# A change to a kernel

A Trainium2 kernel in Tile for eight cores. Each change is traced through the code before it is run; then its result is given, and at the end why.

## The inputs

From the reference program:

~~~python
kernel_name = 'mk_xattn_ffn_d1_seqx_r2_27e98e'
~~~

The reference program's inputs, by name, type and shape, before any split over the cores:

~~~text
x: bfloat16 [1, 4096, 512]
ctx_1024: bfloat16 [1, 3202, 512]
L0_xattn_Wq: bfloat16 [512, 512]
L0_xattn_bq: bfloat16 [512]
L0_xattn_Wk: bfloat16 [512, 512]
L0_xattn_bk: bfloat16 [512]
L0_xattn_Wv: bfloat16 [512, 512]
L0_xattn_bv: bfloat16 [512]
L0_xattn_Wo: bfloat16 [512, 512]
L0_xattn_bo: bfloat16 [512]
L0_ffn_W_experts: bfloat16 [8, 512, 512]
L0_ffn_b_experts: bfloat16 [8, 512]
L0_ffn_W_router: bfloat16 [8, 512]
L0_ffn_b_router: bfloat16 [8]
~~~

## The kernel

This version passes the check below. Lines that stand in the diff are not repeated here, as marked.

~~~python
import numpy as np
import concourse.bass as bass
from concourse import mybir
BF = mybir.dt.bfloat16
F32 = mybir.dt.float32
AF = mybir.ActivationFunctionType
OP = mybir.AluOpType
PSUM = bass.MemoryType.PSUM
D = 512
NK = 4
H = 16
E = 32
HG = 4
S = 3202
SH = 384
REP = S - 8 * SH
NX = REP - 128
NB = 4
SCALE = 1.0 / float(np.sqrt(E))
EPS = 1e-5
# ... lines 21 to 26 stand in the diff
        "L0_ffn_W_experts": (("core_a", "core_b", "hbm"), None, None),
    }
def _consts():
    ident = np.eye(128, dtype=np.float32)
    m2 = np.zeros((128, HG, H), np.float32)
    for p in range(128):
        for g in range(HG):
            m2[p, g, 4 * g + p // 32] = 1.0
    c1 = np.concatenate([ident, m2.reshape(128, 64)], axis=1)
    vm = np.zeros((32, 512), np.float32)
    for r in range(32):
        vm[r, 32 * (r // 2):32 * (r // 2) + 32] = 1.0
# ... lines 39 to 49 stand in the diff
    ctx = ins["ctx_1024"]
# ... lines 51 to 91 stand in the diff
        nc.sync.dma_start(out=xb[:], in_=x[0].rearrange("(t p) d -> p t d", p=128))
        wo_t = cst.tile([128, NK, D], BF, name="wo_t")
        nc.sync.dma_start(out=wo_t[:], in_=ins["L0_xattn_Wo"].rearrange("(k p) o -> p k o", p=128))
        bo_r = cst.tile([1, D], BF, name="bo_r")
        nc.sync.dma_start(out=bo_r[:], in_=ins["L0_xattn_bo"].rearrange("(a o) -> a o", a=1))
        wr = cst.tile([8, D], BF, name="wr")
        nc.sync.dma_start(out=wr[:], in_=ins["L0_ffn_W_router"][:, :])
        br_r = cst.tile([1, NEXP], BF, name="br_r")
        nc.sync.dma_start(out=br_r[:], in_=ins["L0_ffn_b_router"].rearrange("(a o) -> a o", a=1))
# ... lines 101 to 125 stand in the diff
        kbd = big.tile([128, 2, HG, 32], BF, name="kbd")
        vbd = big.tile([32, 2, D], BF, name="vbd")
        pex = big.tile([32, NB, 128], BF, name="pex")
# ... lines 129 to 241 stand in the diff
                quartets = []
                for b in range(NB):
                    for pair in range(2):
                        for gl in range(2):
                            for q in range(6):
                                quartets.append((b, pair, (gl, q)))
                        if pair == 0:
                            quartets.append((b, None, None))
                units = [(m, i) for m in range(len(quartets)) for i in range(4)]
                groups = [units[k:k + GROUP] for k in range(0, len(units), GROUP)]
                acc = {}
                state = {"g": 0}
                miscq = []
                def later(delay, fn):
# ... lines 256 to 265 stand in the diff
                        return 24, c
                    return 4 * pay[1] + c, 2 * pair + pay[0]
                def emit_extra(hh):
                    t = misc([32, 2, 128])
                    for bb in range(2):
                        for g in range(HG):
                            nc.tensor.matmul(t[:, bb, :], lhsT=kbd[:, hh, g, :], rhs=query(slice(0, 128), 2 * hh + bb, g), start=(bb == 0 and g == 0), stop=(g == HG - 1), skip_group_check=True)
                    nc.scalar.activation(pex[:, 2 * hh:2 * hh + 2, :], t[:], AF.Exp, scale=SCALE)
                def emit_scores(us):
                    s = psr.tile([128, GROUP, 512], F32, name="s", bufs=2)
                    for c in range(4):
                        for j, (m, i) in enumerate(us):
                            rows = slice(32 * i, 32 * i + 32)
                            b = quartets[m][0]
                            kt, g = part(m, c)
                            nc.tensor.matmul(s[:, j, c * 128:(c + 1) * 128], lhsT=KT[rows, b // 2, kt * 128:(kt + 1) * 128], rhs=query(rows, b, g), start=True, stop=True)
                    p = pp.tile([128, GROUP, 512], BF, name="p")
                    k = len(us)
                    nc.scalar.activation(p[:, 0:k, :], s[:, 0:k, :], AF.Exp, scale=SCALE)
                    ph = pp.tile([128, GROUP, 256], BF, name="ph", bufs=6)
                    nc.vector.tensor_tensor(ph[:, 0:k, :], p[:, 0:k, 0:256], p[:, 0:k, 256:512], OP.add)
                    for j, u in enumerate(us):
                        where[u] = (p, ph, j)
                where = {}
                def start_pair(b, pair):
                    a = psr.tile([128, 2, 2, 128], F32, name="acc")
                    acc[(b, pair)] = a
                    for gl in range(2):
                        g = 2 * pair + gl
                        nc.tensor.matmul(a[:, 0, gl, :], lhsT=vbd[:, b // 2, g * 128:(g + 1) * 128], rhs=pex[:, b, :], start=(gl == 0), stop=False, skip_group_check=True)
                        nc.tensor.matmul(a[:, 1, gl, :], lhsT=vmask[:, g * 128:(g + 1) * 128], rhs=pex[:, b, :], start=False, stop=False, skip_group_check=True)
                def emit_pv(m, pair):
                    b = quartets[m][0]
                    a = acc[(b, pair)]
                    whole = quartets[m][1] is None
                    for which in range(2 if whole else 1):
                        for c in (range(2 * pair, 2 * pair + 2) if whole else range(4)):
                            kt, g = part(m, c)
                            for i in range(4):
                                p, _, j = where[(m, i)]
                                nc.tensor.matmul(a[32 * i:32 * i + 32, which, g - 2 * pair, :], lhsT=ones32[:] if which else value(kt, b // 2), rhs=p[:, j, c * 128:(c + 1) * 128], start=False, stop=False, skip_group_check=True)
                def emit_sum(m):
                    b, pair, pay = quartets[m]
                    a = acc[(b, pair)]
                    for c in range(2):
                        for i in range(4):
                            _, ph, j = where[(m, i)]
                            nc.tensor.matmul(a[32 * i:32 * i + 32, 1, pay[0], :], lhsT=ones32[:], rhs=ph[:, j, c * 128:(c + 1) * 128], start=False, stop=(pay == (1, 5) and c == 1), skip_group_check=True)
                attnT = {}
                def finish_pair(b, pair):
                    a = acc.pop((b, pair))
                    if pair == 0:
                        attnT[b] = wk.tile([128, HG, 128], BF, name="attnT")
                    ac = wk.tile([128, 2, 2, 128], F32, name="ac", bufs=1)
                    nc.vector.tensor_copy(ac[:], a[:])
                    rc = wk.tile([128, 2, 128], F32, name="rc", bufs=1)
                    nc.vector.reciprocal(rc[:], ac[:, 1, :, :])
                    nc.vector.tensor_tensor(attnT[b][:, 2 * pair:2 * pair + 2, :], ac[:, 0, :, :], rc[:], OP.mult)
                def ffn_stages(b):
                    st = {}
                    def wo(ks, last):
                        def f():
                            if ks[0] == 0:
                                st["o"] = misc([128, D])
# ... lines 330 to 336 stand in the diff
                                layernorm(x1[:], xn[:])
                                st["x1"], st["xn"] = x1, xn
                        return f
                    def tr():
                        t = misc([128, NK, 128], BF)
                        for k in range(NK):
                            nc.tensor.transpose(t[:, k, :], st["xn"][:, k * 128:(k + 1) * 128], ident)
                        x2 = wk.tile([128, NK, 128], BF, name="x2")
                        nc.vector.tensor_copy(x2[:], t[:])
                        st["x2"] = x2
                    def router():
# ... lines 348 to 354 stand in the diff
                        nc.vector.max(m8[:], lg[:])
                        nm = wk.tile([128, 1], F32, name="nm")
                        nc.vector.tensor_scalar(nm[:], m8[:, 0:1], -1.0, None, OP.mult)
                        st["lg"], st["m8"], st["nm"] = lg, m8, nm
                    def gate():
                        ex = wk.tile([128, NEXP], F32, name="ex")
                        sm = wk.tile([128, 1], F32, name="sm")
                        nc.scalar.activation(ex[:], st["lg"][:], AF.Exp, bias=st["nm"][:], accum_out=sm[:])
                        rsm = wk.tile([128, 1], F32, name="rsm")
                        nc.vector.reciprocal(rsm[:], sm[:])
                        wm = wk.tile([128, NEXP], F32, name="wm")
                        nc.vector.scalar_tensor_tensor(wm[:], st["lg"][:], st["m8"][:, 1:2], ex[:], OP.is_ge, OP.mult)
                        wb = wk.tile([128, NEXP], BF, name="wbb")
                        nc.vector.tensor_scalar(wb[:], wm[:], rsm[:], None, OP.mult)
                        st["w"] = wb
                    def wtr():
                        t = misc([8, 128], BF)
                        nc.tensor.transpose(t[:], st["w"][:], ident)
                        wT = wk.tile([8, 128], BF, name="wT")
                        nc.vector.tensor_copy(wT[:], t[:])
                        st["wT"] = wT
                        st["bc"] = wk.tile([128, NEXP, 128], BF, name="bc", bufs=1)
                        st["xs"] = [None] * NEXP
                    def spread(h):
                        def f():
                            t = misc([128, 4, 128])
                            for e in range(4):
                                nc.tensor.matmul(t[:, e, :], lhsT=sel[:, 4 * h + e, :], rhs=st["wT"][:], start=True, stop=True)
                            nc.vector.tensor_copy(st["bc"][:, 4 * h:4 * h + 4, :], t[:])
                            for e in range(4 * h, 4 * h + 4):
                                xs = cst.tile([128, NK, 128], BF, name=f"xs{e}")
                                nc.vector.tensor_tensor(xs[:], st["x2"][:], st["bc"][:, e, :].unsqueeze(1).to_broadcast([128, NK, 128]), OP.mult)
                                st["xs"][e] = xs
                        return f
                    def moe(e, ks):
                        def f():
                            if e == 0 and ks[0] == 0:
                                st["y"] = misc([128, D])
                                nc.tensor.matmul(st["y"][:], lhsT=st["wT"][:], rhs=be_t[:], start=True, stop=False)
                            for k in ks:
                                nc.tensor.matmul(st["y"][:], lhsT=st["xs"][e][:, k, :], rhs=WA[:, e, k, :], start=False, stop=(e == NEXP - 1 and k == NK - 1))
                            if e == NEXP - 1 and ks[-1] == NK - 1:
                                yb = wk.tile([128, D], BF, name="yb")
                                nc.vector.tensor_tensor(yb[:], st["y"][:], st["x1"][:], OP.add)
                                share(YA[b][:], yb[:], 4 + b, repeat="R p f -> S p R f" if b == NB - 1 else "R p f -> S R p f")
                                nc.sync.dma_start(
                                    out=out[0].rearrange("(r t p) d -> t p r d" if b == NB - 1 else "(r t p) d -> t r p d", r=8, p=128)[b],
                                    in_=YA[b][:])
                        return f
                    d = 0 if b == NB - 1 else 1
                    later(2 * d, wo([0, 1], False))
                    later(d, wo([2, 3], True))
                    later(4 * d, tr)
                    later(2 * d, router)
                    later(2 * d, gate)
                    later(2 * d, wtr)
                    later(d, spread(0))
                    later(d, spread(1))
                    for e in range(NEXP):
                        later(d if e else 2 * d, moe(e, [0, 1]))
                        later(d, moe(e, [2, 3]))
                def w_tr(k):
                    def f():
                        t = misc([128, NK, 128], BF)
                        for o in range(4):
                            nc.tensor.transpose(t[:, o, :], wraw[:, o, k * 128:(k + 1) * 128], ident)
                        nc.vector.tensor_copy(wt_own[:, k, :], t[:].rearrange("p o c -> p (o c)"))
                        if k == NK - 1:
                            share(WA[:], wt_own[:], 3, repeat="R p k o -> S p R k o")
                    return f
                def wr_tr():
                    t = misc([128, NK, NEXP], BF)
# ... lines 427 to 439 stand in the diff
                    b, pair, pay = quartets[m]
                    ready = (4 * m + 3) // GROUP
                    if pay == (0, 0):
                        if pair == 0:
                            tail.append((-1 if b else ready + 1, 0, lambda b=b: start_pair(b, 0)))
                        else:
                            tail += sums
                            sums = []
                            tail.append((0, 0, lambda b=b: finish_pair(b, 0)))
                            tail.append((-1, 0, lambda b=b: start_pair(b, 1)))
                            tail.append((0, 4, lambda m=m - 1: emit_pv(m, 1)))
                    tail.append((ready + LAG, 4, lambda m=m, pair=pair: emit_pv(m, pair or 0)))
                    if pair is not None:
                        sums.append((ready + LAG + 1, 2, lambda m=m: emit_sum(m)))
                        if len(sums) > 2:
                            tail.append(sums.pop(0))
                    if pay == (1, 5) and pair == 1:
                        tail += sums
                        sums = []
                        tail.append((0, 0, lambda b=b: (finish_pair(b, 1), ffn_stages(b))))
                state["hold"] = -1
                def drain(n):
                    cost = 0
                    while tail and cost < 8 and n > state["hold"]:
                        ready, c, fn = tail[0]
                        if ready > n:
                            return cost
                        if ready == -1 and not state.get("waited"):
                            state["hold"] = n + 1
                            state["waited"] = True
                            return cost
                        state["waited"] = False
                        tail.pop(0)
                        fn()
                        cost += c
                    return cost
# ... lines 476 to 481 stand in the diff
                            miscq.pop(0)[1]()
                n = len(groups)
                while tail:
                    state["g"] = n
                    drain(n)
                    n += 1
                while miscq:
                    miscq.pop(0)[1]()
~~~

## The check

Each version is built for the chip and then run in the instruction-level simulator with its race detector on. The run must end, and the outputs must be finite and agree with the reference within bounds. A version can fail by a data race, a semaphore race, a deadlock, NaN or inf, wrong values, a read of memory that it has not written, or a refusal by the build. The simulator fills memory that was never written with NaN and refuses most reads of bytes that still belong to an earlier tile. Tile gives a tile its slot at its first write; tiles of one tag take their slots in the order in which the code first writes them, while other ready work may be reordered; a deadlock over slots is found when the kernel is built. The race detector takes semaphore waits and drains, with what follows from them, as order. Queue order serves between TensorE's matmuls and transposes, except in the row-tile case below; on another engine it does not order a compute instruction's write after an earlier compute instruction's read, whatever the distance. It also counts as data races, when nothing orders them, two engines on one PSUM bank and 32-partition quadrant, reads included; two matmuls from different row tiles of one tiling mode into one bank and quadrant; and two Pool instructions in which different Q7 cores both read or both write the same 16 partitions, the cores being counted from each operand's start partition. A wait on an engine's compute instruction covers its earlier compute instructions. Most reads of SBUF or PSUM bytes last written under another tensor's name are refused, padding included.

## Change 1, to the kernel above

~~~diff
--- before.py
+++ after.py
@@ -21,6 +21,7 @@
 NEXP = 8
 GROUP = 3
 LAG = 2
+WARM = 8
 def input_shard_spec():
     return {
         "x": (None, ("core_a", "core_b", "hbm"), None),
@@ -39,11 +40,11 @@
     sel = np.zeros((8, 8, 128), np.float32)
     for e in range(8):
         sel[e, e, :] = 1.0
-    rep = np.zeros((64, 2, 128), np.float32)
+    rep = np.zeros((64, 128), np.float32)
     for p in range(64):
         for i in range(4):
-            rep[p, p // 32, 32 * i + p % 32] = 1.0
-    return c1, vm, sel.reshape(8, 1024), rep.reshape(64, 256)
+            rep[p, 32 * i + p % 32] = 1.0
+    return c1, vm, sel.reshape(8, 1024), rep
 def kernel(tc, ins, outs):
     nc = tc.nc
     x = ins["x"]
@@ -51,41 +52,39 @@
     out = outs[0]
     ET = mybir.EngineType
     c1_np, vm_np, sel_np, rep_np = _consts()
-    pid = nc.sync.partition_id()
     with tc.tile_pool(name="cst", bufs=1) as cst, \
             tc.tile_pool(name="big", bufs=1) as big, \
             tc.tile_pool(name="pp", bufs=8) as pp, \
             tc.tile_pool(name="wk", bufs=2) as wk:
+        xq = big.tile([128, 4, D], BF, name="xq")
+        xv = x[0].rearrange("(r g i) d -> g r (i d)", g=4, i=4)
+        for g in range(4):
+            (nc.sync if g % 2 else nc.scalar).dma_start(out=xq[32 * g:32 * g + 32].rearrange("p i d -> p (i d)"), in_=xv[g])
+        c1f = cst.tile([128, 192], BF, name="c1f")
+        nc.gpsimd.dma_start(out=c1f[:], in_=nc.inline_tensor(c1_np, name="c1tab")[:])
+        ident = c1f[:, 0:128]
+        pid = nc.sync.partition_id()
         xo = big.tile([128, 4, D], BF, name="xo")
         nc.sync.dma_start(out=xo[:, 0:3, :], in_=ctx[0, bass.ds(pid * SH, SH), :].rearrange("(t p) d -> p t d", p=128))
         wk_t = cst.tile([128, NK, D], BF, name="wk_t")
         nc.scalar.dma_start(out=wk_t[:], in_=ins["L0_xattn_Wk"].rearrange("(k p) o -> p k o", p=128))
-        c1f = cst.tile([128, 192], BF, name="c1f")
-        nc.gpsimd.dma_start(out=c1f[:], in_=nc.inline_tensor(c1_np, name="c1tab")[:])
-        ident = c1f[:, 0:128]
-        xq = big.tile([128, 4, D], BF, name="xq")
-        xv = x[0].rearrange("(r g i) d -> i g r d", g=4, i=4)
-        for i in range(4):
-            for g in range(4):
-                nc.sync.dma_start(out=xq[32 * g:32 * g + 32, i, :], in_=xv[i, g])
-        nc.scalar.dma_start(out=xo[:, 3, :], in_=ctx[0, 8 * SH:8 * SH + 128, :])
+        nc.sync.dma_start(out=xo[:, 3, :], in_=ctx[0, 8 * SH:8 * SH + 128, :])
         xe = big.tile([NX, D], BF, name="xe")
-        nc.scalar.dma_start(out=xe[:], in_=ctx[0, 8 * SH + 128:S, :])
+        nc.sync.dma_start(out=xe[:], in_=ctx[0, 8 * SH + 128:S, :])
+        bk_r = cst.tile([1, D], BF, name="bk_r")
+        nc.gpsimd.dma_start(out=bk_r[:], in_=ins["L0_xattn_bk"].rearrange("(a o) -> a o", a=1))
+        bq16 = cst.tile([16, 4, E], BF, name="bq16")
+        nc.gpsimd.dma_start(out=bq16[:], in_=ins["L0_xattn_bq"].rearrange("(h a e) -> h a e", a=1, e=E).to_broadcast([16, 4, E]))
         wq_t = cst.tile([128, NK, D], BF, name="wq_t")
         nc.scalar.dma_start(out=wq_t[:], in_=ins["L0_xattn_Wq"].rearrange("(k p) o -> p k o", p=128))
-        bk4 = cst.tile([4, 128], BF, name="bk4")
-        nc.gpsimd.dma_start(out=bk4[:], in_=ins["L0_xattn_bk"].rearrange("(g p) -> g p", p=128))
-        bq16 = cst.tile([16, 4, E], BF, name="bq16")
-        for i in range(4):
-            nc.gpsimd.dma_start(out=bq16[:, i, :], in_=ins["L0_xattn_bq"].rearrange("(h e) -> h e", e=E))
+        rept = cst.tile([64, 128], BF, name="rept")
+        nc.gpsimd.dma_start(out=rept[:], in_=nc.inline_tensor(rep_np, name="reptab")[:])
         wv_t = cst.tile([128, NK, D], BF, name="wv_t")
-        nc.scalar.dma_start(out=wv_t[:], in_=ins["L0_xattn_Wv"].rearrange("(k p) o -> p k o", p=128))
+        nc.sync.dma_start(out=wv_t[:], in_=ins["L0_xattn_Wv"].rearrange("(k p) o -> p k o", p=128))
         bvb = cst.tile([128, D], BF, name="bvb")
         nc.gpsimd.dma_start(out=bvb[:], in_=ins["L0_xattn_bv"].rearrange("(a o) -> a o", a=1).to_broadcast([128, D]))
         vmask = cst.tile([32, D], BF, name="vmask")
         nc.gpsimd.dma_start(out=vmask[:], in_=nc.inline_tensor(vm_np, name="vmtab")[:])
-        rept = cst.tile([64, 2, 128], BF, name="rept")
-        nc.gpsimd.dma_start(out=rept[:].rearrange("p a b -> p (a b)"), in_=nc.inline_tensor(rep_np, name="reptab")[:])
         wraw = big.tile([128, NK, D], BF, name="wraw")
         nc.sync.dma_start(out=wraw[:], in_=ins["L0_ffn_W_experts"][0].rearrange("(t p) i -> p t i", p=128))
         xb = big.tile([128, NB, D], BF, name="xb")
@@ -101,25 +100,27 @@
         be_t = cst.tile([8, D], BF, name="be_t")
         nc.sync.dma_start(out=be_t[:], in_=ins["L0_ffn_b_experts"][:, :])
         sel = cst.tile([8, 8, 128], BF, name="sel")
-        nc.gpsimd.dma_start(out=sel[:].rearrange("e a b -> e (a b)"), in_=nc.inline_tensor(sel_np, name="seltab")[:])
+        nc.sync.dma_start(out=sel[:].rearrange("e a b -> e (a b)"), in_=nc.inline_tensor(sel_np, name="seltab")[:])
         ones32 = cst.tile([128, 32], BF, name="ones32")
         nc.vector.memset(ones32[:], 1.0)
-        ones_r = cst.tile([1, 128], BF, name="ones_r")
-        nc.vector.memset(ones_r[:], 1.0)
+        ones_w = cst.tile([1, SH], BF, name="ones_w")
+        nc.vector.memset(ones_w[:], 1.0)
+        ones_r = ones_w[:, 0:128]
         neghalf = cst.tile([128, 1], F32, name="neghalf")
         nc.vector.memset(neghalf[:], -0.5)
         zw = cst.tile([128, 512], BF, name="zw")
         nc.vector.memset(zw[:], 0.0)
         KR = big.tile([64, 8, SH + REP], BF, name="KR")
-        VA = big.tile([128, 8, 5, 64], BF, name="VA")
-        QR = big.tile([128, 8, 2, 4, 32], BF, name="QR")
+        VA = [big.tile([128, 8, 5, E], BF, name=f"VA{h}") for h in range(2)]
+        QR = [big.tile([128, 8, 4, 32], BF, name=f"QR{h}") for h in range(2)]
         WA = big.tile([128, 8, NK, D], BF, name="WA")
         YA = [nc.dram_tensor(f"ya{b}", [8, 128, D], BF) for b in range(NB - 1)]
         YA.append(big.tile([128, 8, D], BF, name="YA3"))
         k_own = big.tile([64, 8, SH + REP], BF, name="k_own")
-        v_own = big.tile([128, 5, D], BF, name="v_own")
-        nc.vector.memset(v_own[:, 4, :], 0.0)
-        q_own = big.tile([128, H, 128], BF, name="q_own")
+        v_own = [big.tile([128, 5, 8 * E], BF, name=f"v_own{h}") for h in range(2)]
+        for h in range(2):
+            nc.vector.memset(v_own[h][:, 4, :], 0.0)
+        q_own = [big.tile([128, 8, 128], BF, name=f"q_own{h}") for h in range(2)]
         wt_own = big.tile([128, NK, D], BF, name="wt_own")
         cT = big.tile([128, NK, SH + REP], BF, name="cT")
         KT = big.tile([128, 2, 25 * 128], BF, name="KT")
@@ -129,113 +130,126 @@
         cex = big.tile([128, NK, 32], BF, name="cex")
         xT = big.tile([128, NK, 4, 128], BF, name="xT")
         wrT = cst.tile([128, NK, NEXP], BF, name="wrT")
-        bkf = cst.tile([128, 4], F32, name="bkf")
         bqf = cst.tile([128, H], F32, name="bqf")
         def layernorm(src, dst):
             st = wk.tile([128, 6], F32, name="st")
             nc.vector.bn_stats(st[:], src)
             mv = wk.tile([128, 2], F32, name="mv")
             nc.vector.bn_aggr(mv[:], st[:])
-            ve = wk.tile([128, 1], F32, name="ve")
-            nc.vector.tensor_scalar(ve[:], mv[:, 1:2], EPS, None, OP.add)
             rs = wk.tile([128, 1], F32, name="rs")
-            nc.gpsimd.tensor_tensor(rs[:], ve[:], neghalf[:], OP.pow)
+            nc.gpsimd.tensor_scalar(rs[:], mv[:, 1:2], EPS, -0.5, OP.add, OP.pow)
             nc.vector.tensor_scalar(dst, src, mv[:, 0:1], rs[:], OP.subtract, OP.mult)
         with tc.collective(
             replica_groups=[list(range(8))],
-            shared_outs=[KR[:], VA[:], QR[:], WA[:]] + [y[:] for y in YA],
-            sems=4 + NB,
+            shared_outs=[KR[:], VA[0][:], VA[1][:], QR[0][:], QR[1][:], WA[:]] + [y[:] for y in YA],
+            sems=7 + NB,
         ) as cc, tc.manual_schedule(engines={ET.PE, ET.Activation}):
             def share(dst, src, sem, **pat):
                 inc = cc.remote_dma_broadcast_einops(dst, src, remote_sem=cc.sems[sem], **pat)
                 cc.wait_inc(cc.sems[sem], inc, acquire=[dst])
-            with tc.tile_pool(name="ps0", bufs=8, space=PSUM) as ps0:
+            def copy(eng, dst, src):
+                if eng == 0:
+                    nc.scalar.activation(dst, src, AF.Copy)
+                else:
+                    nc.vector.tensor_copy(dst, src)
+            def k_matmuls(hh, kp, s, lo, n):
+                for k in range(NK + 1):
+                    for u in range(4):
+                        col = (4 * s + u) * 64 + hh * E
+                        nc.tensor.matmul(
+                            kp[32 * u:32 * u + 32, :],
+                            lhsT=wk_t[:, k, col:col + E] if k < NK else bk_r[:, col:col + E],
+                            rhs=cT[:, k, lo:lo + n] if k < NK else ones_w[:, 0:n], start=(k == 0), stop=(k == NK))
+            def q_heads(hh, c0, n, alloc):
+                qp = alloc([128, n, 128])
+                for c in range(c0, c0 + n):
+                    h = 2 * c + hh
+                    for k in range(NK):
+                        for i in range(4):
+                            nc.tensor.matmul(qp[32 * i:32 * i + 32, c - c0, :], lhsT=wq_t[:, k, h * E:(h + 1) * E], rhs=xT[:, k, i, :], start=(k == 0), stop=(k == NK - 1))
+                bias = bqf[:].rearrange("p (c h) -> p h c", h=2)[:, hh, c0:c0 + n]
+                nc.vector.tensor_tensor(q_own[hh][:, c0:c0 + n, :], qp[:], bias.unsqueeze(2).to_broadcast([128, n, 128]), OP.add)
+            def v_tile(hh, t, alloc):
+                rows = 128 if t < 4 else 32
+                vp = alloc([rows, 8 * E])
+                for k in range(NK):
+                    nc.tensor.matmul(
+                        vp[:].rearrange("p (c e) -> p c e", e=E),
+                        lhsT=cT[:, k, t * 128:(t + 1) * 128] if t < 4 else cex[:, k, :],
+                        rhs=wv_t[:, k, :].rearrange("p (c h e) -> p h c e", h=2, e=E)[:, hh], start=(k == 0), stop=(k == NK - 1))
+                nc.vector.tensor_tensor(
+                    v_own[hh][0:rows, t, :].rearrange("p (c e) -> p c e", e=E), vp[:].rearrange("p (c e) -> p c e", e=E),
+                    bvb[0:rows, :].rearrange("p (c h e) -> p h c e", h=2, e=E)[:, hh], OP.add)
+            def share_k(hh):
+                share(KR[32 * hh:32 * hh + 32], k_own[32 * hh:32 * hh + 32], 4 * hh, rearrange="R p S f -> S p R f")
+            def share_q(hh):
+                share(QR[hh][:].rearrange("p r g q -> p r (g q)"), q_own[hh][:], 4 * hh + 1, rearrange="R p S f -> S p R f")
+            def share_v(hh):
+                share(VA[hh][:], v_own[hh][:], 4 * hh + 2, rearrange="R p t (S f) -> S p R t f")
+            def replicate(hh, r, alloc, eng):
+                n = SH if r < 8 else REP
+                part = slice(32 * hh, 32 * hh + 32)
+                src = KR[part, r, 0:SH] if r < 8 else KR[part, 0, SH:SH + REP]
+                kp = alloc([128, n])
+                nc.tensor.matmul(kp[:], lhsT=rept[part, :], rhs=src, start=True, stop=True)
+                m = min(n, SH) if r < 8 else 128
+                copy(eng, KT[:, hh, r * SH:r * SH + m], kp[:, 0:m])
+                if r == 8:
+                    kex = wk.tile([128, NX], BF, name="kex")
+                    nc.vector.tensor_copy(kex[:], kp[:, 128:REP])
+                    nc.vector.tensor_tensor(
+                        kbd[:, hh].rearrange("p g (h j) -> p g h j", j=NX),
+                        kex[:].unsqueeze(1).unsqueeze(1).to_broadcast([128, HG, H, NX]),
+                        c1f[:, 128:192].rearrange("p (g h) -> p g h", g=HG).unsqueeze(3).to_broadcast([128, HG, H, NX]),
+                        OP.mult)
+            def spread_v(hh):
+                nc.vector.tensor_tensor(
+                    vbd[:, hh].rearrange("p (j d) -> p j d", d=E),
+                    VA[hh][0:32, 0, 4, :].unsqueeze(1).to_broadcast([32, H, E]),
+                    vmask[:].rearrange("p (j d) -> p j d", d=E), OP.mult)
+            with tc.tile_pool(name="ps0", bufs=4, space=PSUM) as ps0:
+                def alloc0(shape, dt=F32):
+                    return ps0.tile(shape, dt, name="ps")
                 scr = wk.tile([128, 1], F32, name="scr")
                 nc.scalar.activation(scr[:], neghalf[:], AF.Exp)
-                wps = ps0.tile([128, 512], F32, name="ps")
-                for i in range(8):
+                wps = alloc0([128, 512])
+                for i in range(WARM):
                     nc.tensor.matmul(wps[:], lhsT=zw[:, 0:128], rhs=zw[:], start=True, stop=True)
-                def transpose_rows(src, rows, col, dst):
-                    tp = ps0.tile([128, NK, 128], BF, name="ps")
+                def transpose_rows(src, rows, dst, eng):
+                    tp = alloc0([128, NK, 128], BF)
                     for k in range(NK):
                         nc.tensor.transpose(tp[:, k, 0:rows], src[:, k * 128:(k + 1) * 128], ident[0:rows, 0:rows])
-                    nc.vector.tensor_copy(dst[:, :, col:col + rows], tp[:, :, 0:rows])
-                for t in range(3):
-                    transpose_rows(xo[:, t, :], 128, t * 128, cT)
-                transpose_rows(xo[:, 3, :], 128, SH, cT)
-                transpose_rows(xe[:], NX, SH + 128, cT)
-                tp = ps0.tile([128, 4], BF, name="ps")
-                nc.tensor.transpose(tp[:], bk4[:], ident[0:4, 0:4])
-                nc.vector.tensor_copy(bkf[:], tp[:])
-                for s in range(4):
-                    for lo, n in ((0, SH), (SH, REP)):
-                        kp = ps0.tile([128, n], F32, name="ps")
-                        for k in range(NK):
-                            for u in range(2):
-                                nc.tensor.matmul(kp[64 * u:64 * u + 64, :], lhsT=wk_t[:, k, (2 * s + u) * 64:(2 * s + u + 1) * 64], rhs=cT[:, k, lo:lo + n], start=(k == 0), stop=(k == NK - 1))
-                        for u in range(2):
-                            rows = slice(64 * u, 64 * u + 64)
-                            if u == 0:
-                                nc.scalar.activation(k_own[:, 2 * s + u, lo:lo + n], kp[rows, :], AF.Identity, bias=bkf[rows, s:s + 1])
-                            else:
-                                nc.vector.tensor_scalar(k_own[:, 2 * s + u, lo:lo + n], kp[rows, :], bkf[rows, s:s + 1], None, OP.add)
-                share(KR[:], k_own[:], 0, rearrange="R p S f -> S p R f")
+                    copy(eng, dst, tp[:, :, 0:rows])
+                for t in range(4):
+                    transpose_rows(xo[:, t, :], 128, cT[:, :, t * 128:(t + 1) * 128], t % 2)
+                transpose_rows(xe[:], NX, cT[:, :, SH + 128:SH + REP], 0)
+                xh = [big.tile([128, D], BF, name=f"xh{i}") for i in range(4)]
                 for i in range(4):
-                    xh = wk.tile([128, D], BF, name="xh")
-                    layernorm(xq[:, i, :], xh[:])
-                    tp = ps0.tile([128, NK, 128], BF, name="ps")
-                    for k in range(NK):
-                        nc.tensor.transpose(tp[:, k, :], xh[:, k * 128:(k + 1) * 128], ident)
-                    nc.vector.tensor_copy(xT[:, :, i, :], tp[:])
-                tp = ps0.tile([128, H], F32, name="ps")
+                    layernorm(xq[:, i, :], xh[i][:])
+                kpa = ps0.tile([128, 2, 512], F32, name="kpa", bufs=1)
+                kpb = ps0.tile([128, 2, 512], F32, name="kpb", bufs=1)
+                for lo, n, kp in ((0, SH, kpa), (SH, REP, kpb)):
+                    for s in range(2):
+                        k_matmuls(0, kp[:, s, 0:n], s, lo, n)
+                    for u in range(4):
+                        copy(int(u == 3 if n == SH else u > 0), k_own[0:32, :, lo:lo + n].rearrange("p (s u) f -> p u s f", u=4)[:, u], kp[32 * u:32 * u + 32, :, 0:n])
+                share_k(0)
+                tp = alloc0([128, H])
                 nc.tensor.matmul(tp[:], lhsT=bq16[:].rearrange("h i e -> h (i e)"), rhs=ident[0:16, 0:16], start=True, stop=True)
                 nc.vector.tensor_copy(bqf[:], tp[:])
-                for h4 in range(4):
-                    qp = ps0.tile([128, 4, 128], F32, name="ps")
-                    for hh in range(4):
-                        h = 4 * h4 + hh
-                        for k in range(NK):
-                            for i in range(4):
-                                nc.tensor.matmul(qp[32 * i:32 * i + 32, hh, :], lhsT=wq_t[:, k, h * E:(h + 1) * E], rhs=xT[:, k, i, :], start=(k == 0), stop=(k == NK - 1))
-                    nc.vector.tensor_tensor(q_own[:, 4 * h4:4 * h4 + 4, :], qp[:], bqf[:, 4 * h4:4 * h4 + 4].unsqueeze(2).to_broadcast([128, 4, 128]), OP.add)
-                share(QR[:].rearrange("p r h g q -> p r h (g q)"), q_own[:], 1, rearrange="R p (S h) f -> S p R h f")
-                for t in range(4):
-                    vp = ps0.tile([128, D], F32, name="ps")
-                    for k in range(NK):
-                        nc.tensor.matmul(vp[:], lhsT=cT[:, k, t * 128:(t + 1) * 128], rhs=wv_t[:, k, :], start=(k == 0), stop=(k == NK - 1))
-                    nc.vector.tensor_tensor(v_own[:, t, :], vp[:], bvb[:], OP.add)
+                for i in range(4):
+                    transpose_rows(xh[i][:], 128, xT[:, :, i, :], i % 2)
+                q_heads(0, 0, 4, alloc0)
+                q_heads(0, 4, 4, alloc0)
+                share_q(0)
                 nc.vector.tensor_copy(
                     cex[:].rearrange("p k (h j) -> p k h j", j=NX),
                     cT[:, :, SH + 128:SH + REP].unsqueeze(2).to_broadcast([128, NK, H, NX]))
-                vp = ps0.tile([32, D], F32, name="ps")
-                for k in range(NK):
-                    nc.tensor.matmul(vp[:], lhsT=cex[:, k, :], rhs=wv_t[:, k, :], start=(k == 0), stop=(k == NK - 1))
-                nc.vector.tensor_tensor(v_own[0:32, 4, :], vp[:], bvb[0:32, :], OP.add)
-                share(VA[:], v_own[:], 2, rearrange="R p t (S f) -> S p R t f")
-                def replicate(hh, r, alloc, eng):
-                    n = SH if r < 8 else REP
-                    src = KR[:, r, 0:SH] if r < 8 else KR[:, 0, SH:SH + REP]
-                    kp = alloc([128, n])
-                    nc.tensor.matmul(kp[:], lhsT=rept[:, hh, :], rhs=src, start=True, stop=True)
-                    m = min(n, SH) if r < 8 else 128
-                    if eng == 0:
-                        nc.scalar.activation(KT[:, hh, r * SH:r * SH + m], kp[:, 0:m], AF.Copy)
-                    else:
-                        nc.vector.tensor_copy(KT[:, hh, r * SH:r * SH + m], kp[:, 0:m])
-                    if r == 8:
-                        kex = wk.tile([128, NX], BF, name="kex")
-                        nc.vector.tensor_copy(kex[:], kp[:, 128:REP])
-                        nc.vector.tensor_tensor(
-                            kbd[:, hh].rearrange("p g (h j) -> p g h j", j=NX),
-                            kex[:].unsqueeze(1).unsqueeze(1).to_broadcast([128, HG, H, NX]),
-                            c1f[:, 128:192].rearrange("p (g h) -> p g h", g=HG).unsqueeze(3).to_broadcast([128, HG, H, NX]),
-                            OP.mult)
-                        nc.vector.tensor_tensor(
-                            vbd[:, hh].rearrange("p (j d) -> p j d", d=E),
-                            VA[0:32, 0, 4, hh * E:(hh + 1) * E].unsqueeze(1).to_broadcast([32, H, E]),
-                            vmask[:].rearrange("p (j d) -> p j d", d=E), OP.mult)
-                for n, r in enumerate([8, 0, 1, 2, 3, 4, 5, 6, 7]):
-                    replicate(0, r, lambda sh: ps0.tile(sh, F32, name="ps"), 1 if r == 8 else n % 2)
+                for t in range(5):
+                    v_tile(0, t, alloc0)
+                share_v(0)
+                for n, r in enumerate([0, 1, 8, 2, 3, 4, 5, 6, 7]):
+                    replicate(0, r, alloc0, n % 2)
             with tc.tile_pool(name="psr", bufs=1, space=PSUM, reuse_waits="tile") as psr:
                 def misc(shape, dt=F32):
                     return psr.tile(shape, dt, name="misc")
@@ -256,10 +270,10 @@
                     base = miscq[-1][0] if miscq else state["g"]
                     miscq.append((max(base, state["g"]) + delay, fn))
                 def query(rows, b, g):
-                    return QR[rows, 4 * (b % 2):4 * (b % 2) + 4, b // 2, g, :]
+                    return QR[b // 2][rows, 4 * (b % 2):4 * (b % 2) + 4, g, :]
                 def value(kt, hh):
                     r, t = (kt // 3, kt % 3) if kt < 24 else (0, 3)
-                    return VA[:, r, t, hh * E:(hh + 1) * E]
+                    return VA[hh][:, r, t, :]
                 def part(m, c):
                     b, pair, pay = quartets[m]
                     if pair is None:
@@ -330,7 +344,7 @@
                             for k in ks:
                                 nc.tensor.matmul(st["o"][:], lhsT=attnT[b][:, k, :], rhs=wo_t[:, k, :], start=(k == 0), stop=False)
                             if last:
-                                nc.tensor.matmul(st["o"][:], lhsT=ones_r[:], rhs=bo_r[:], start=False, stop=True)
+                                nc.tensor.matmul(st["o"][:], lhsT=ones_r, rhs=bo_r[:], start=False, stop=True)
                                 x1 = wk.tile([128, D], F32, name="x1")
                                 nc.vector.tensor_tensor(x1[:], st["o"][:], xb[:, b, :], OP.add)
                                 xn = wk.tile([128, D], BF, name="xn")
@@ -348,7 +362,7 @@
                         t = misc([128, NEXP])
                         for k in range(NK):
                             nc.tensor.matmul(t[:], lhsT=st["x2"][:, k, :], rhs=wrT[:, k, :], start=(k == 0), stop=False)
-                        nc.tensor.matmul(t[:], lhsT=ones_r[:], rhs=br_r[:], start=False, stop=True)
+                        nc.tensor.matmul(t[:], lhsT=ones_r, rhs=br_r[:], start=False, stop=True)
                         lg = wk.tile([128, NEXP], F32, name="lg")
                         nc.vector.tensor_copy(lg[:], t[:])
                         m8 = wk.tile([128, 8], F32, name="m8")
@@ -427,13 +441,35 @@
                     for k in range(NK):
                         nc.tensor.transpose(t[:, k, :], wr[:, k * 128:(k + 1) * 128], ident[0:8, 0:8])
                     nc.vector.tensor_copy(wrT[:], t[:])
-                emit_extra(0)
                 for k in range(NK):
                     later(1, w_tr(k))
                 later(1, wr_tr)
-                for r in range(9):
-                    later(2, lambda r=r: replicate(1, r, misc, 1))
-                later(2, lambda: emit_extra(1))
+                def k_late(s, lo, n):
+                    kp = misc([128, n])
+                    k_matmuls(1, kp[:], s, lo, n)
+                    for u in range(4):
+                        copy(1, k_own[32:64, 4 * s + u, lo:lo + n], kp[32 * u:32 * u + 32, :])
+                    if (s, lo) == (1, SH):
+                        share_k(1)
+                def q_late(c):
+                    q_heads(1, c, 2, misc)
+                    if c == 6:
+                        share_q(1)
+                def v_late(t):
+                    v_tile(1, t, misc)
+                    if t == 4:
+                        share_v(1)
+                for s in range(2):
+                    later(1, lambda s=s: k_late(s, 0, SH))
+                for s in range(2):
+                    later(1, lambda s=s: k_late(s, SH, REP))
+                for c in range(0, 8, 2):
+                    later(1, lambda c=c: q_late(c))
+                for t in range(5):
+                    later(1, lambda t=t: v_late(t))
+                for n, r in enumerate([8, 0, 1, 2, 3, 4, 5, 6, 7]):
+                    later(2 if n == 0 else 1, lambda r=r: replicate(1, r, misc, 1))
+                later(1, lambda: (spread_v(1), emit_extra(1)))
                 tail = []
                 sums = []
                 for m in range(len(quartets)):
@@ -476,6 +512,9 @@
                 for n, us in enumerate(groups):
                     state["g"] = n
                     emit_scores(us)
+                    if n == 0:
+                        spread_v(0)
+                        emit_extra(0)
                     cost = drain(n)
                     for _ in range(2 if cost == 0 else 1 if cost <= 6 else 0):
                         if miscq and miscq[0][0] <= n:
~~~

### Trace

1. The hunks in order.
 - Constants: `WARM = 8`; `rep` becomes `[64, 128]`.
 - Loads: `xq` comes in four DMAs; `pid` moves down; `bk4` gives way to `bk_r` `[1, D]`; `bq16` is one broadcast DMA; `rept` is `[64, 128]`; queues change.
 - Buffers: `ones_w` `[1, SH]`; `VA`, `QR`, `v_own` and `q_own` are split in two; `bkf` and `ve` go.
 - Collective: `shared_outs` is regrouped, `sems=7 + NB`, and the helpers use semaphores `4 * hh`, `4 * hh + 1` and `4 * hh + 2`.
 - First phase: `ps0` has `bufs=4` plus `kpa` and `kpb`; four `xh` tiles sit in `big`; only half 0 of K, Q and V is shared.
 - Second phase: `query` and `value` index lists; `k_late`, `q_late` and `v_late` go through `misc`; `spread_v(0)` and `emit_extra(0)` follow the first scores.

2. `xq`. The old view was "(r g i) d -> i g r d", with row r of group g and slot i landing at `xq[32g+r, i]`. The new `xv[g]` is `[r, (i d)]` into the same place. The four i rows are contiguous in DRAM, so the bytes are the same.

3. K projection. For s=0, u=0, hh=0 the column is 0; for s=1, u=3 it is 7*64=448. Core c owns columns 64c to 64c+63, and half hh takes 32 of them, as `k_own[0:32, c]` needs. `kpa` is `[128, 2, 512]` F32, 4 KiB, so s selects a bank, and u selects a quadrant. Does `start=(k == 0)` clear a neighbour's bits? The Trainium skill's PSUM page puts the clear at one bank times the written quadrants, so the four u groups are independent. At k=4 the bias runs as `bk_r[:, col:col + E]` against `ones_w[:, 0:n]`, K=1, n at most 384. Both were written in full. This closes.

4. PSUM totals. `ps0`: 4 slots of one bank, plus `kpa` 2 and `kpb` 2, is 8. `psr`: `s` takes 3 banks times 2, plus `acc` and `misc`, is 8. Both fit exactly.

5. The copies from `kpa`. u 0 to 2 go to ScalarE and u 3 to VectorE, on different quadrants; for `kpb` u 0 goes to ScalarE and the rest to VectorE. The destination slice `[32, 2, n]` equals the source shape. In `k_late` the move from PSUM partitions 32u to `k_own[32:64]` starts at 32, a quadrant start. No conflict shows.

6. `replicate`. `rept[part, :]` and `KR[part, ...]` both start at 32*hh with K=32. `rep[p, 32i + p%32]` gives each of the four output strips a copy. Right for both halves.

7. GpSimd `tensor_scalar(rs, mv[:, 1:2], EPS, -0.5, add, pow)`: all operands are in SBUF, and `pow` already ran on this engine as a `tensor_tensor`. No PSUM operand is involved.

8. Q and V. `bqf` viewed "(c h) -> h c" at `[hh, c0:c0+n]` picks head 2c+hh, the same as `h = 2 * c + hh`. `v_tile` takes columns c*64+hh*32. `v_own[h][:, 4, :]` is zeroed before rows 0 to 31 are written. `spread_v(0)` precedes `emit_extra(0)` and the first drain, and `start_pair` reads `vbd` later. Closes.

9. Semaphores. Half 1 uses `share(KR..., 4 * hh)` = 4, Q 5, V 6. The line kept in `moe` is `share(YA[b][:], yb[:], 4 + b, ...)`, giving 4, 5, 6, 7. Was it moved to 7+b? The hunks on either side both carry an offset of 14 lines and contain no such edit, so it is unchanged. Semaphore 4 therefore counts both K half 1 and `YA[0]`. A quick core may send `YA[0]` while another core still waits for a third core's K half 1. Nothing makes the sender wait for that receiver's wait. Different increments can meet one wait. This is a semaphore race, if the kernel builds.

10. SBUF space. The growth is `xh` from 2 to 4 slots (+2048), `bk_r` for `bk4` (+768), `ones_w` (+512), `rept` (-256), and `bkf` and `ve` gone (about -96): near 2976 bytes. The total is large, so bytes are added.
 - `cst`: four weights 16384; `c1f` 384; `bk_r`, `bvb`, `vmask`, `bo_r`, `wr`, `be_t`, `zw` 7168; `bq16` and `rept` 512; `sel` 2048; `ones_w` 768; `ones32`, `wrT`, `bqf` 192; `br_r` and `neghalf` padded 64; eight `xs` 8192. Sum 35712.
 - `big`: `xq`, `xo`, `wraw`, `xb` 16384; `xe` 1024; `KR` and `k_own` 16448; `VA` and `v_own` 10240; `QR` and `q_own` 8192; `WA` 32768; `YA3` 8192; `wt_own` 4096; `cT` 4112; `KT` 12800; `kbd` 512; `vbd` 2048; `pex` 1024; `cex` 256; `xT` 4096; `xh` 4096. Sum 126288.
 - `pp`: `p` 8*3072=24576; `ph` 6*1536=9216. Sum 33792.
 - `wk`: `x1` 4096; `xn`, `x2`, `attnT`, `yb` 8192; `wT` 512; `ac` 2048; `rc` 1024; `bc` 2048; thirteen small tags at 2*32 bytes, 832. Sum 18752.
 - Total 214544 bytes.

11. Against the limit. The Trainium skill's SBUF page gives 224 KiB active per partition, less 16 KiB of descriptor scratch, about 208 KiB, which is 212992 bytes. The total is 1552 bytes over. Does the old kernel fit by the same count? 214544-2976 is about 211570, some 1400 below the limit, which agrees with its passing. Partial tiles such as `bk_r` take their bytes on every partition, so they cannot be discounted. All four pools are open together, and `big` has its own slots for each `xh{i}` name, so nothing is shared. The overrun stands, with the limit given only as approximate.

12. Weighing. Two faults remain. The SBUF overrun is met at build, on every schedule. The reuse of semaphores 4 to 6 would show as a semaphore race should the allocator have slightly more room than counted. The build comes first, so a refusal for lack of space is the forecast, with the semaphore race next.

Verdict before the run: the build refuses it (chance of passing: 4 in 100).

### Result

The version was refused by the build.

~~~text
ValueError: only gpsimd can initiate dmas that cast (dtypes that differ, or float32r to float32r), but attempted to cast in_=AP(tensor=DRamTensorHandle(name='seltab', shape=VecI64([8, 1024]), dtype=dt.float32, base_partition=0, manual_sbuf_range=None, manual_base_name=None, donated_from=None), offset=0, ap=[[1024, 8], [1, 1024]], const_val=None, runtime_checks=(), dep_tracking_offset=None) to out=AP(tensor=Tile(name='sel_150', shape=VecI64([128, 8, 128]), dtype=dt.bfloat16, base_partition=0, manual_sbuf_range=None, manual_base_name=None, donated_from=None), offset=0, ap=[[1024, 8], [1, 1024]], const_val=None, runtime_checks=(), dep_tracking_offset=None)
~~~

## Trying a fix

The message says that only gpsimd may start a DMA that casts. The source `seltab` is float32 `[8, 1024]`; the destination `sel` is bfloat16. Change 1 moved this load from `nc.gpsimd` to `nc.sync`. The other printed inline tables, `c1tab`, `reptab` and `vmtab`, still load through `nc.gpsimd`, so only `sel` needs the Pool queue back. The stopped build hides two faults of the trace. Step 9: `4 + b` meets half 1 on semaphores 4 to 6; `7 + b` gives 7 to 10, which `sems=7 + NB` covers. Steps 10 and 11: the space total passes about 208 KiB. `wt_own` is `[128, NK, D]`, idle until `w_tr`, and its four rows can hold all four `xh`, so the change keeps them alive together without 4096 further bytes.

~~~diff
--- before.py
+++ after.py
@@ -101,5 +101,5 @@
         nc.sync.dma_start(out=be_t[:], in_=ins["L0_ffn_b_experts"][:, :])
         sel = cst.tile([8, 8, 128], BF, name="sel")
-        nc.sync.dma_start(out=sel[:].rearrange("e a b -> e (a b)"), in_=nc.inline_tensor(sel_np, name="seltab")[:])
+        nc.gpsimd.dma_start(out=sel[:].rearrange("e a b -> e (a b)"), in_=nc.inline_tensor(sel_np, name="seltab")[:])
         ones32 = cst.tile([128, 32], BF, name="ones32")
         nc.vector.memset(ones32[:], 1.0)
@@ -224,7 +224,7 @@
                     transpose_rows(xo[:, t, :], 128, cT[:, :, t * 128:(t + 1) * 128], t % 2)
                 transpose_rows(xe[:], NX, cT[:, :, SH + 128:SH + REP], 0)
-                xh = [big.tile([128, D], BF, name=f"xh{i}") for i in range(4)]
+                xh = [wt_own[:, i, :] for i in range(4)]
                 for i in range(4):
-                    layernorm(xq[:, i, :], xh[i][:])
+                    layernorm(xq[:, i, :], xh[i])
                 kpa = ps0.tile([128, 2, 512], F32, name="kpa", bufs=1)
                 kpb = ps0.tile([128, 2, 512], F32, name="kpb", bufs=1)
@@ -239,5 +239,5 @@
                 nc.vector.tensor_copy(bqf[:], tp[:])
                 for i in range(4):
-                    transpose_rows(xh[i][:], 128, xT[:, :, i, :], i % 2)
+                    transpose_rows(xh[i], 128, xT[:, :, i, :], i % 2)
                 q_heads(0, 0, 4, alloc0)
                 q_heads(0, 4, 4, alloc0)
@@ -411,5 +411,5 @@
                                 yb = wk.tile([128, D], BF, name="yb")
                                 nc.vector.tensor_tensor(yb[:], st["y"][:], st["x1"][:], OP.add)
-                                share(YA[b][:], yb[:], 4 + b, repeat="R p f -> S p R f" if b == NB - 1 else "R p f -> S R p f")
+                                share(YA[b][:], yb[:], 7 + b, repeat="R p f -> S p R f" if b == NB - 1 else "R p f -> S R p f")
                                 nc.sync.dma_start(
                                     out=out[0].rearrange("(r t p) d -> t p r d" if b == NB - 1 else "(r t p) d -> t r p d", r=8, p=128)[b],
~~~

The cast now runs on the permitted queue. Each collective buffer has its own semaphore, the highest being 10 of 11. The space total falls to about 210460 bytes, below 212992. The reuse of `wt_own` adds an order that Tile tracks: `w_tr` writes after the transposes have read. Remaining risks are the partition-sliced `share` of `KR` and whether half 1 of `KT` is emitted before batch 2 reads it; the queue length suggests that it is. Chance of passing: 72 in 100.

The patched version was refused by the build.

~~~text
AssertionError: tensor_scalar on nc.gpsimd: op0=add and op1=pow must each be one of bypass, add, subtract, mult, max, min, is_equal, is_gt, is_ge, is_le, is_lt, the Pool engine's TENSOR_SCALAR op set (neuron-cc: NCC_IXCG966 "Instruction engine check failed (Pool)"; a bit-vector op pair is a Vector-engine-only form there, NCC_IBIR766). not_equal and the bit-vector ops run on nc.vector.tensor_scalar; divide, pow, mod and abs_max on neither engine's tensor_scalar
~~~

### A second try, on top of the first

The first fault is gone: the build passes the `sel` load and stops at one that it hid. The message concerns `nc.gpsimd.tensor_scalar(rs[:], mv[:, 1:2], EPS, -0.5, OP.add, OP.pow)` in `layernorm`. `op0=add` is in the Pool set and `op1=pow` is not; the message adds that `pow` runs in neither engine's `tensor_scalar`. Step 7 inferred the form from the `tensor_tensor` use, which is another instruction. Change 1 fused two instructions into this one. A repair has to take `pow` out of `tensor_scalar`. The earlier pair does so: VectorE adds `EPS` into `ve`, and GpSimd raises `ve` to `neghalf` through `tensor_tensor`, a form that passed before. `neghalf` is still allocated and filled. No other printed `tensor_scalar` uses `pow`, and `layernorm` serves both phases, so one edit covers all calls.

~~~diff
--- before.py
+++ after.py
@@ -138,5 +138,7 @@
             nc.vector.bn_aggr(mv[:], st[:])
             rs = wk.tile([128, 1], F32, name="rs")
-            nc.gpsimd.tensor_scalar(rs[:], mv[:, 1:2], EPS, -0.5, OP.add, OP.pow)
+            ve = wk.tile([128, 1], F32, name="ve")
+            nc.vector.tensor_scalar(ve[:], mv[:, 1:2], EPS, None, OP.add)
+            nc.gpsimd.tensor_tensor(rs[:], ve[:], neghalf[:], OP.pow)
             nc.vector.tensor_scalar(dst, src, mv[:, 0:1], rs[:], OP.subtract, OP.mult)
         with tc.collective(
~~~

Both restored instructions passed in the kernel before the change, and all their operands are in SBUF. The tag `ve` costs two padded slots, 64 bytes, so the total stays near 210530 and below 212992. What this stop may still hide is later in the build or the run: the `share` of 32 partitions of `KR`, the transposes that read slices of `wt_own`, and the order of `replicate(1)` before batch 2. Chance of passing: 70 in 100.

The patched version passed the check.

The run confirms that the patches cure both refusals for the check; the patched version was not run on a chip. No run tested `7 + b` or the reuse of `wt_own` alone, so neither is proven needed. The fused `tensor_scalar` is given up, and the `w_tr` writes now follow the `xh` reads; two rotating `xh` slots in `wk` would also save space. "Each collective buffer has its own semaphore" is false: `KR` uses 0 and 4.

## Why change 1 failed

The deciding rule is in the message and on the Trainium skill's DMA page: a cast during DMA belongs to GpSimd's software descriptor path. Before the change, the `sel` load was itself an `nc.gpsimd.dma_start`.

The second refusal has its own rule, also given by its message: the Pool engine's `tensor_scalar` takes `add` but not `pow`. An operation legal in one instruction of an engine need not be legal in another. GpSimd's `tensor_tensor` built and passed with `pow`. Before the change, the addition ran on VectorE into `ve`, and only the power ran on GpSimd.

On a chip. The build refuses this version, so no program exists and nothing reaches a chip.

The trace in hindsight. The build's refusal was forecast, but by a wrong cause. No step tested the DMA queues against the dtypes: step 1 says only "queues change".

Step 12 is false in "Two faults remain": the cast and the `pow` operation are two more, and the runs reported these two. Step 7 accepted the new `tensor_scalar` on the evidence of a `tensor_tensor`; the build of the first try refused it.

Step 10's addends sum to 214544. Padded to 32 bytes, `cT` takes 4128 rather than 4112, so the total is 214560 and the excess in step 11 is 1568. Whether the allocator would refuse it was not run, and the limit is approximate.

Step 9's shared semaphores 4 to 6 stand in the printed code. No run reached them: the patched version, which passed, already had `7 + b`.

To carry over. When a change moves a DMA to another queue, compare the dtypes of its source and destination: a float32 inline table loaded into a bf16 tile casts, and only GpSimd may issue that DMA. When a change fuses two instructions, check each operation against the set of the new instruction on its engine.
